# A change to a kernel

A Trainium2 kernel in raw Bass for eight cores. Each change is traced through the code before it is run; then its result is given, and at the end why.

## The inputs

From the reference program:

~~~python
kernel_name = 'mk_recurrent_d2_jaxref_r8_6f845b'
~~~

The reference program's inputs, by name, type and shape, before any split over the cores:

~~~text
L0_attn_x: float32 [4, 512, 256]
L0_attn_Wq: float32 [256, 256]
L0_attn_Wk: float32 [256, 256]
L0_attn_Wv: float32 [256, 256]
L0_attn_Wo: float32 [256, 256]
L0_attn_bo: float32 [256]
L0_ffn_gate_W_packed: int32 [2048, 128]
L0_ffn_gate_scales: float32 [2048, 8]
L0_ffn_up_W_packed: int32 [2048, 128]
L0_ffn_up_scales: float32 [2048, 8]
L0_ffn_down_W_packed: int32 [256, 1024]
L0_ffn_down_scales: float32 [256, 64]
L1_attn_w_q: float32 [256, 2048]
L1_attn_b_q: float32 [2048]
L1_attn_w_k: float32 [256, 2048]
L1_attn_b_k: float32 [2048]
L1_attn_w_v: float32 [256, 2048]
L1_attn_b_v: float32 [2048]
L1_attn_w_o: float32 [2048, 256]
L1_attn_b_o: float32 [256]
L1_ffn_gate_w: float32 [16, 256]
L1_ffn_expert_bias: float32 [16]
L1_ffn_w1: float32 [16, 256, 176]
L1_ffn_w2: float32 [16, 176, 256]
L1_ffn_w3: float32 [16, 256, 176]
L1_ffn_sw1: float32 [256, 352]
L1_ffn_sw2: float32 [352, 256]
L1_ffn_sw3: float32 [256, 352]
~~~

## The kernel

This version passes the check below. Parts that the changes do not touch are left out, as marked.

~~~python
from contextlib import ExitStack
import concourse.bass as bass
import numpy as np
from concourse import mybir
F32 = mybir.dt.float32
F16 = mybir.dt.float16
BF16 = mybir.dt.bfloat16
I32 = mybir.dt.int32
U16 = mybir.dt.uint16
U8 = mybir.dt.uint8
FP8 = mybir.dt.float8e3
ALU = mybir.AluOpType
ACT = mybir.ActivationFunctionType
AX = mybir.AxisListType
P = 128
B, T, D = 4, 512, 256
CORES = 8
SHARERS = CORES // B
NT = T // P
OWN = T // SHARERS
NO = OWN // P
DC = D // P
H0, HD0 = 16, 16
# ... lines 24 to 35 left out
STACK = 3 * HD0
ROWS = STACK + 2
SHIFT = 64.0
SHIFT_PAIR = float(np.full(2, SHIFT, np.float16).view(np.float32)[0])
VCOL, VLO, VPAD = 2 * HD0 + 1, HD0 + 1, 2 * HD0 + 2
KEYPLACE = {0: (0, 0, 0), 1: (1, 0, T), 3: (1, 3 * P, T + 3 * P), 2: (2, 0, 2 * T)}
PTW = 2 * T + 2 * P
ROWPLACE = {3: (0, 0), 2: (1, 0), 0: (1, 3 * P), 1: (2, 0)}
# ... lines 44 to 46 left out
    first = t // SHARERS * SHARERS * P + t % SHARERS
# ... lines 48 to 50 left out
        self.sem, self.n = sem, 0
# ... lines 52 to 56 left out
def split_product(pe, out, lhs, rhs, start, stop):
    mm = None
    n = len(lhs)
    for c in range(n):
        for i, (a, b) in enumerate(((0, 0), (0, 1), (1, 0))):
            mm = pe.matmul(out, lhs[c][a], rhs[c][b], start=start and c == 0 and i == 0,
                           stop=stop and c == n - 1 and i == 2, skip_group_check=True)
    return mm
# ... lines 65 to 68 left out
class LayerNorm:
    def __init__(self, nc, ctx, tag, x, xT, ident, eps_tile, banks, interleaved, xn, parts):
        sb = lambda n, s, d: ctx.enter_context(nc.sbuf_tensor(f"{n}_{tag}", s, d))
        sem = lambda n: ctx.enter_context(nc.semaphore(f"{n}_{tag}"))
        self.x, self.ident, self.banks, self.interleaved, self.xn, self.parts = x, ident, banks, interleaved, xn, parts
# ... lines 74 to 149 left out
        sb = lambda name, shape, dt, c=ctx: c.enter_context(nc.sbuf_tensor("s_" + name, shape, dt))
        stored = ctx.enter_context(nc.semaphore("output_stored"))
        x = sb("x", [P, NT, D], F32)
        xT = sb("xT", [P, 2, DC, T], F16)
        ident, ident_b = sb("ident", [P, P], F16), sb("ident_b", [P, P], BF16)
        zeros = sb("zeros", [P, P], F16)
        eps_tile = sb("eps", [P, 1], F32)
        mine = sb("mine", [P, SHARERS], F32)
        bqkv = [sb(f"b{n}1", [P, H1], F32) for n in "qkv"]
        psum = [ctx.enter_context(nc.psum_tensor(f"bank{i}", [P, 512], F32)) for i in range(8)]
# ... lines 160 to 171 left out
STAGE = 1024
HALF0 = MLP // 2
CODE_SCALE = 2.0 ** 14
GROUPS, SPREAD = 8, P // 8
LOADS = 2
class Fp4Buffers:
    def __init__(self, nc, ctx):
        sb = lambda n, s, d: ctx.enter_context(nc.sbuf_tensor("fp4_" + n, s, d))
        self.codes = [sb(f"codes{m}", [P, MLP], I32) for m in range(3)]
        self.scales = [[sb(f"scale_{n}{m}", [P, MLP], dt) for m in range(3)] for n, dt in (("hi", BF16), ("lo", F16))]
        self.packed = sb("packed", [P, 2, HALF0], U16)
        self.code, self.sign = sb("code", [P, 2, HALF0], U16), sb("sign", [P, 2, HALF0], U16)
        self.each = sb("each", [P, 3, P], F32)
        self.each_hi, self.each_lo = sb("each_hi", [P, 3, P], BF16), sb("each_lo", [P, 3, P], F16)
def layer0(nc, A, x, xT, mine, ident, ident_b, zeros, eps_tile, fp4, wqk1, wv1, bqkv, psum):
    SC = HD0 ** -0.5
    with ExitStack() as c:
        sb = lambda n, s, d, cc=c: cc.enter_context(nc.sbuf_tensor("b0_" + n, s, d))
        sem = lambda n: c.enter_context(nc.semaphore("b0_" + n))
# ... lines 191 to 193 left out
        wqkv = sb("wqkv", [P, 2, DC, 3 * D], F16)
# ... lines 195 to 199 left out
        qs, ks = sb("qs", [P, H0 // 2, T], F16), sb("ks", [P, H0 // 2, T], F16)
        vs = sb("vs", [P, NT, H0, VPAD], F16)
        nm = sb("nm", [P, 4, 2, 2, NT], F32)
        nmp = sb("nmp", [P, 4, 2, 2, 2, NT], F16)
        nmT = sb("nmT", [32, 4, P], F16)
        ex = sb("ex", [P, 2, PTW], F32)
        pT = sb("pT", [P, 2, 2, PTW], F16)
        g4 = sb("g4", [P, 4, T], F32)
        gsq, ga, gt, gb = (g4[:, i, :] for i in range(4))
# ... lines 209 to 220 stand in the diff
        early.close()
        o = sb("o", [P, NT, D], F32)
        orec, osum = sb("orec", [P, NT, 2], F32), sb("osum", [P, NT, 2, HD0], F32)
        oparts = sb("oparts", [P, 2, NT, P], F16)
        oT = sb("oT", [P, DC, 2, T], F16)
        flat = pT[:, :, :, :].rearrange("p a b w -> p (a b w)")
# ... lines 227 to 237 stand in the diff
        codes_loaded = [sem(f"codes_loaded{u}") for u in range(LOADS)]
        scales_loaded = [sem(f"scales_loaded{u}") for u in range(LOADS)]
# ... lines 240 to 247 stand in the diff
            sem(n) for n in ("st_mm", "exp_done", "p_hi", "p_lo", "av_mm", "o_read", "o_done"))
        o_lo, ot_mm, ot_done, wo_mm = (sem(n) for n in ("o_lo", "ot_mm", "ot_done", "wo_mm"))
        g_mm, u_mm, sq_r, ga_r, gt_r, gb_r, gp_r, h_hi, h_lo, d_mm = (
            sem(n) for n in ("g_mm", "u_mm", "sq", "ga", "gt", "gb", "gp", "h_hi", "h_lo", "d_mm"))
# ... lines 252 to 258 stand in the diff
        def piece_parts(i):
            w, m = pieces[i]
            cols = slice(0, STAGE)
            return (wqk1[:, m, 0, cols], wqk1[:, m, 1, cols]) if w == "wqk" else (wv1[:, 0, m, cols], wv1[:, 1, m, cols])
# ... lines 263 to 269 left out
        def w_target(u, nib):
            m, half = UNITS[u]
            cols = slice(half * HALF0, (half + 1) * HALF0)
            if m < 2:
                return wffn[m][:, 0, nib, cols], wffn[m][:, 1, nib, cols]
# ... lines 275 to 280 stand in the diff
        def hidden_lo(eng, s):
            eng.wait_ge(gp_r, s + 1)
            eng.wait_ge(h_hi, s + 1)
            eng.tensor_tensor(hT[:, s % 2, 1, :], gp[:, :], hT[:, s % 2, 0, :], ALU.subtract).then_inc(h_lo, 1)
# ... lines 285 to 288 left out
        def probs_hi(eng, h):
            eng.wait_ge(exp_done, 3 * h + 3)
            if h >= 2:
                eng.wait_ge(av_mm, h - 1)
            if h < P_HI_ON_ACT:
                ins = eng.activation(pT[:, h % 2, 0, :], ex[:, h % 2, :], ACT.Copy)
            else:
# ... lines 296 to 302 stand in the diff
        TURN_STEP = 14
        START_FILL = (14, 2, 7)
        NORM_FILL = 32
        with nc.Block() as block:
            @block.sync
            def _(sp):
# ... lines 309 to 311 left out
                def load_codes(u):
                    m, half = UNITS[u]
                    cols = slice(half * HALF0, (half + 1) * HALF0)
                    if u >= LOADS:
                        sp.wait_ge(codes_loaded[u % LOADS], 16 * (u // LOADS))
                    sp.dma_start(fp4.codes[m][:, cols], A[f"codes{m}"][:, cols]).then_inc(codes_loaded[u % LOADS], 16)
                def spread_scales(u):
                    m, half = UNITS[u]
                    cols = slice(half * HALF0, (half + 1) * HALF0)
                    if u >= LOADS:
                        sp.wait_ge(scales_loaded[u % LOADS], 32 * (u // LOADS))
# ... lines 323 to 346 stand in the diff
                        r = 64 * par + STACK
                        sp.dma_start(qs[r:r + 2, 2 * g:2 * g + 2, :].rearrange("a m (t q) -> a (m t) q", q=P),
                                     nmT[16 * par:16 * par + 16, g, :]).then_inc(nm_rows[g], 16)
# ... lines 350 to 372 stand in the diff
                maxima_in(1)
                maxima_in(2)
                sp.wait_ge(w_done, 4 * len(UNITS))
                sp.wait_ge(qkvo_lo, 4)
                for i, (w, m) in enumerate(pieces):
                    if i >= 2:
                        sp.wait_ge(a_lo[i % 2], i // 2)
                    sp.dma_start(stage[:, i % 2, :], A["wqk1" if w == "wqk" else "wv1"][
                        m * P:(m + 1) * P, 0:STAGE]).then_inc(a_loaded[i % 2], 16)
                    if i == 1:
                        maxima_in(3)
# ... lines 384 to 391 stand in the diff
                for m in (ident, ident_b, causal, causal_t, zeros):
                    pool.memset(m[:, :], 0.0).then_inc(made, 1)
                pool.wait_ge(made, 6)
                for m in (ident, ident_b):
                    pool.affine_select(out=m[:, :], in_=m[:, :], compare_op=ALU.not_equal, fill=1.0, base=0,
                                       pattern=[[-1, P]], channel_multiplier=1).then_inc(made, 1)
                for m, sign in ((causal[:, T - P:T], 1), (causal_t[:, :], -1)):
                    pool.affine_select(out=m, in_=m, compare_op=ALU.is_ge, fill=MASKED, base=0,
                                       pattern=[[-sign, P]], channel_multiplier=sign).then_inc(made, 1)
# ... lines 401 to 417 stand in the diff
                    h = s - 1
# ... lines 419 to 429 left out
            def _(pe):
                def fill(bank, n):
                    zeros4 = zeros[:, :].rearrange("p (a q) -> p a q", a=1).broadcast_to([P, NT, P])
                    for _ in range(n):
                        pe.matmul(bank[:, :].rearrange("p (a q) -> p a q", a=NT), zeros[:, :], zeros4, start=True, stop=True,
                                  skip_group_check=True)
# ... lines 436 to 448 stand in the diff
                            mm = pe.matmul(X[b][:, col:col + w], q[:, i * P:(i + 1) * P], k[:, 0:w], start=True,
                                           stop=True, skip_group_check=True)
                        mm.then_inc(m_mm, 1)
                def maxima_rows(g):
# ... lines 453 to 466 stand in the diff
                            col = KEYPLACE[kb][1]
                            w = T - kb * P
                            pe.matmul(X[b][:, col:col + w], ks[first:first + ROWS, row, kb * P:(kb + 1) * P],
                                      qs[first:first + ROWS, row, kb * P:T], start=n == 0, stop=False,
                                      skip_group_check=True)
                    for b in range(3):
                        for kb in BANKKEYS[b]:
                            col = KEYPLACE[kb][1]
                            mm = pe.matmul(X[b][:, col:col + P], ident_b[:, :], causal_t[:, :], start=False, stop=True,
                                           skip_group_check=True)
                        mm.then_inc(st_mm, 1)
                def weighted(h):
# ... lines 479 to 484 stand in the diff
                        pe.wait_ge(ot_done, 1)
                    for t in range(NT):
                        col = (t * 2 + h % 2) * VCOL
                        for kb in range(t + 1):
                            src = KEYPLACE[kb][2] + (t - kb) * P
                            for a, w in ((0, VCOL), (1, VLO)):
                                mm = pe.matmul(O[:, col:col + w], pT[:, h % 2, a, src:src + P], vs[:, kb, h, 0:w],
                                               start=kb == 0 and a == 0, stop=kb == t and a == 1, skip_group_check=True)
                    mm.then_inc(av_mm, 1)
                def hidden(m, s):
                    bank, done = ((GB, g_mm), (UB, u_mm))[m]
                    if s % 8 == 0:
# ... lines 497 to 502 stand in the diff
                def down(s, tiles):
                    if s % 8 == 0:
                        pe.wait_ge(w_done, 4 * ((s // 8) * 3 + 3))
                    pe.wait_ge(h_lo, s + 1)
                    for t in tiles:
                        mm = split_product(pe, FB[t // 2][:, (t % 2) * D:(t % 2 + 1) * D],
# ... lines 509 to 511 left out
                def output_turn(cc, pairs_read):
                    pe.wait_ge(o_lo, cc + 1)
                    pe.wait_ge(o_read, pairs_read)
                    for a in range(2):
                        for t in range(NT):
                            mm = pe.transpose(TURN[:, (a * NT + t) * P:(a * NT + t + 1) * P], oparts[:, a, t, :], ident[:, :])
                    mm.then_inc(ot_mm, 1)
                pe.wait_ge(made, 10)
                for j in range(2):
                    fill(FB[0], START_FILL[j])
                    ln.tensor(pe, j)
# ... lines 523 to 548 stand in the diff
                    late = h % 4 == 0 and f >= 0
                    if 0 <= h < H0 and not late:
# ... lines 551 to 553 left out
                    if s == H0 + 1:
# ... lines 555 to 562 stand in the diff
                        hidden(1, f)
# ... lines 564 to 600 left out
                    elif 0 <= f - 1 and s != TURN_STEP:
                        down(f - 1, range(NT))
            @block.scalar
# ... lines 604 to 610 stand in the diff
                def unit_pack(u):
                    m, half = UNITS[u]
                    act.wait_ge(codes_loaded[u % LOADS], 16 * (u // LOADS + 1))
                    if u >= 2:
                        act.wait_ge(code_ready, u - 1)
                    act.activation(fp4.packed[:, u % 2, :],
                                   fp4.codes[m][:, half * HALF0:(half + 1) * HALF0].bitcast(U8)[:, 0:4 * HALF0:4],
                                   ACT.Copy).then_inc(pack_done, 1)
# ... lines 619 to 625 left out
                act.activation(fp4.each[:, :, :], fp4.each[:, :, :], ACT.Copy, scale=CODE_SCALE).then_inc(each_split[0], 1)
                act.wait_ge(each_split[0], 1)
                act.activation(fp4.each_hi[:, :, :], fp4.each[:, :, :], ACT.Copy).then_inc(each_split[0], 1)
# ... lines 629 to 655 stand in the diff
                        if h >= 2:
                            act.wait_ge(p_lo, h - 1)
                        for b, (c0, c1) in enumerate(((0, T), (T, 2 * T), (2 * T, PTW))):
# ... lines 659 to 676 left out
                    for u in late_units(s - 1):
                        if u + 1 < len(UNITS):
                            unit_pack(u + 1)
                    for i in piece_steps(s):
# ... lines 681 to 686 stand in the diff
                            act.wait_ge(gb_r, f)
                        act.activation(gt, ga, ACT.Tanh, scale=GELU_K * GELU_C).then_inc(gt_r, 1)
# ... lines 689 to 702 left out
            def _(dve):
                done = Count(bits)
                def unit_bits(u):
                    byte = fp4.packed[:, u % 2, :]
                    dve.wait_ge(pack_done, u + 1)
                    if u:
                        dve.wait_ge(w_done, 4 * u)
                    for nib, (mask, up, sign, top) in enumerate(((0x07, 9, 0x08, 12), (0x70, 5, 0x80, 8))):
                        done(dve.tensor_scalar(fp4.code[:, nib, :], byte, mask, up, ALU.bitwise_and, ALU.logical_shift_left))
# ... lines 712 to 726 stand in the diff
                        dve.wait_ge(m_mm, 3 * h + b + 1)
                        for i in BANKROWS[b]:
                            col = ROWPLACE[i][1]
                            w = (i + 1) * P
                            ins = dve.tensor_tensor_reduce(out=masked[:, b * T + col:b * T + col + w], in0=X[b][:, col:col + w],
                                                           in1=causal[:, T - w:T], scale=-1.0, scalar=-MASKED,
                                                           op0=ALU.add, op1=ALU.min,
                                                           accum_out=nm[:, g, par, m, i:i + 1])
                        ins.then_inc(max_done, 1)
                    if h % 4 == 3:
                        flat = nm[:, g].rearrange("p r m t -> p r (m t)")
                        parts = nmp[:, g].rearrange("p r a m t -> p r a (m t)")
                        dve.wait_ge(max_done, 3 * h + 3)
                        done(dve.tensor_scalar(parts[:, :, 0, :], flat, 1.0 / SHIFT, None, ALU.mult))
                        done.wait(dve)
                        dve.scalar_tensor_tensor(out=parts[:, :, 1, :], in0=flat, scalar=1.0 / SHIFT, in1=parts[:, :, 0, :],
                                                 op0=ALU.mult, op1=ALU.subtract).then_inc(nmp_done, 1)
                o4 = O[:, 0:NT * 2 * VCOL].rearrange("p (t h e) -> p t h e", t=NT, e=VCOL)
                def output_begin(hp):
                    dve.wait_ge(av_mm, 2 * hp + 2)
# ... lines 747 to 754 stand in the diff
                    done.wait(dve)
                    dve.tensor_tensor(osum[:, :, :, :], osum[:, :, :, :], o4[:, :, :, VLO:VCOL], ALU.add).then_inc(o_read, 1)
# ... lines 757 to 760 left out
                def output_parts(cc):
# ... lines 762 to 764 left out
                    half = o[:, :, cc * P:(cc + 1) * P]
# ... lines 766 to 771 stand in the diff
                for j in range(2):
                    ln.vector_shift(dve, j)
                    ln.normalise(dve, j)
                ln.low(dve, 0)
# ... lines 776 to 795 stand in the diff
                        probs_hi(dve, h)
                    if s == H0 + 1:
                        output_begin(H0 // 2 - 1)
                    f = s - FLAG
                    if 0 <= f < NCH0:
# ... lines 801 to 803 left out
                        dve.scalar_tensor_tensor(out=ga, in0=gsq, scalar=1.0 / GELU_C, in1=GB[:, :],
                                                 op0=ALU.add, op1=ALU.mult).then_inc(ga_r, 1)
# ... lines 806 to 813 stand in the diff
                            dve.wait_ge(gp_r, f)
                        dve.scalar_tensor_tensor(out=gb, in0=gt, scalar=1.0, in1=GB[:, :],
                                                 op0=ALU.add, op1=ALU.mult).then_inc(gb_r, 1)
                        dve.wait_ge(u_mm, f + 1)
# ... lines 818 to 831 stand in the diff
                        output_parts(0)
                    if s == STEPS - 1:
# ... lines 834 to 843 stand in the diff
                def twice_silu(i):
# ... lines 845 to 872 left out
SHARE_ROWS = SHARE_LO + E + 1
# ... lines 874 to 879 left out
class Pieces:
    def __init__(self, nc, ctx, A, wqk, wv, wo, experts):
        sem = lambda n: ctx.enter_context(nc.semaphore(n))
        self.A, self.wqk, self.wv, self.wo, self.experts = A, wqk, wv, wo, experts
        self.stage = ctx.enter_context(nc.sbuf_tensor("s_stage_pieces", [P, 2, PIECE1], F32))
        self.loaded = [sem(f"piece_loaded{i}") for i in range(2)]
# ... lines 886 to 891 left out
        self.early = H1
# ... lines 893 to 895 left out
        kind, k = self.order[i][0:2]
        A, full = self.A, self.stage[:, i % 2, :]
        if kind in ("wqk", "wv"):
# ... lines 899 to 936 left out
    bank = psum[(0, 4)[m] + n % 2]
    for u, ch in enumerate(PAIRS[n]):
        mm = split_product(pe, bank[:, u * OWN:(u + 1) * OWN],
                           [[experts.w13[m][:, a, c2, ch * P:(ch + 1) * P] for a in range(2)] for c2 in range(DC)],
                           [[xo[:, a, c2, :] for a in range(2)] for c2 in range(DC)], True, True)
    return mm
def attention1(nc, A, xT, xo, mine, ident, ident_b, zeros, wqk, wv, wo, bqkv, experts, pieces, psum):
    SC = HD1 ** -0.5
    NI = H1
    KEYS = [BLOCK * (j + 1) for j in range(NO)]
    FILLS = (1, 0)
# ... lines 948 to 952 left out
    with ExitStack() as c:
        sb = lambda n, s, d: c.enter_context(nc.sbuf_tensor("a_" + n, s, d))
        sem = lambda n: c.enter_context(nc.semaphore("a_" + n))
# ... lines 956 to 965 left out
        idle = sb("idle", [P, 1], F32)
# ... lines 967 to 969 left out
        SB, TB, JB, AO, FB = psum[0:2], psum[2:4], psum[4:6], psum[6], psum[7]
# ... lines 971 to 973 left out
        LOGITS, TURN = AO[:, OWN:OWN + NO * E], AO[:, OWN:2 * OWN].bitcast(F16)
        LOGITS_STEP, SHARE_STEP = 2, 11
        wg32, wg = sb("wg32", [P, DC, E], F32), sb("wg", [P, 2, DC, E], F16)
        bias = sb("bias", [P, E], F32)
# ... lines 978 to 990 left out
        s_mm, biased, exp_done = sem("s_mm"), sem("bias_ready"), sem("exp_done")
# ... lines 992 to 995 left out
        made, mask_done = sem("made"), sem("mask_done")
# ... lines 997 to 1251 left out
                def maxima(n, f):
                    i = FILLS[f]
                    w = KEYS[i]
                    dve.wait_ge(s_mm, n * 2 + f + 1)
                    if n == 0:
                        dve.wait_ge(mask_done, 1)
                    if f == 0 and n >= 2:
                        dve.wait_ge(exp_done, n * 2 - 2)
                        dve.wait_ge(pn_lo, n - 1)
                    dve.tensor_tensor_reduce(out=ex[:, n % 2, PCOL[i]:PCOL[i] + w], in0=SB[f][:, 0:w],
                                             in1=unseen.rearrange("p a k -> p (a k)")[:, 2 * BLOCK - w:2 * BLOCK],
                                             scale=-SC, scalar=-MASKED, op0=ALU.add, op1=ALU.min,
                                             accum_out=nbias[:, n % 2, i:i + 1]).then_inc(biased, 1)
# ... lines 1265 to 1363 left out
        sb = lambda n, s, d: c.enter_context(nc.sbuf_tensor("m_" + n, s, d))
        sem = lambda n: c.enter_context(nc.semaphore("m_" + n))
# ... lines 1366 to 1369 left out
        GB, CB, UB, FB = psum[0:2], psum[2:4], psum[4:6], psum[6]
# ... lines 1371 to 1499 left out
        codes, scales = i[f"L0_ffn_{name}_W_packed"], i[f"L0_ffn_{name}_scales"]
# ... lines 1501 to 1552 left out
~~~

## The check

Each version is built for the chip and then run in the instruction-level simulator with its race detector on. The run must end, and the outputs must be finite and agree with the reference within bounds. A version can fail by a data race, a semaphore race, a deadlock, NaN or inf, wrong values, a read of memory that it has not written, or a refusal by the build. The simulator fills memory that was never written with NaN and refuses most reads of bytes that still belong to an earlier tile. The race detector takes semaphore waits and drains, with what follows from them, as order. Queue order serves between TensorE's matmuls and transposes, except in the row-tile case below; on another engine it does not order a compute instruction's write after an earlier compute instruction's read, whatever the distance. It also counts as data races, when nothing orders them, two engines on one PSUM bank and 32-partition quadrant, reads included; two matmuls from different row tiles of one tiling mode into one bank and quadrant; and two Pool instructions in which different Q7 cores both read or both write the same 16 partitions, the cores being counted from each operand's start partition. A wait on an engine's compute instruction covers its earlier compute instructions. Most reads of SBUF or PSUM bytes last written under another tensor's name are refused, padding included.

## Change 1, to the kernel above

~~~diff
--- before.py
+++ after.py
@@ -209,12 +209,14 @@
         et, eb = g4[:, 0:2, :], g4[:, 2:4, :]
         gp = sb("gp", [P, T], F32)
         idle = sb("idle", [P, 1], F32)
+        shift_rows = sb("shift_rows", [P, 2], F32)
         hT = sb("hT", [P, 2, 2, T], F16)
         early = ExitStack()
         qst = ex[:, :, :].rearrange("p a w -> p (a w)")[:, 0:DC * 3 * D].rearrange("p (c n) -> p c n", c=DC)
         ost = gp[:, :].rearrange("p (c n) -> p c n", c=DC)
         bost = stage[0:1, 0, 0:D]
         raw = sb("raw", [P, 2, 4, T], F16, early)
+        pick = sb("pick", [P, 2, 2, P // HD0, 4, HD0], F16, early)
         xn = hT[:, :, :, :].rearrange("p a b t -> p (a b t)").bitcast(F32).rearrange("p (j t d) -> p j t d", j=2, d=D)
         xn_parts = sb("xn_parts", [P, 2, 2, 2, DC, P], F16, early)
         ln = LayerNorm(nc, early, "ln0", x, xT, ident, eps_tile, psum[4:6], True, xn, xn_parts)
@@ -227,11 +229,13 @@
         xn1 = flat[:, 0:4 * T].bitcast(F32).rearrange("p (j t d) -> p j t d", j=2, d=D)
         parts1 = flat[:, 4 * T:8 * T].rearrange("p (j a t c q) -> p j a t c q", j=2, a=2, t=2, c=DC)
         ln1 = LayerNorm(nc, c, "ln1", x, xT, ident, eps_tile, psum[4:6], False, xn1, parts1)
-        scr = nc.dram_tensor("qk_stacks", [4, P // HD0, STACK, T], F16, kind="Internal").ap()
+        scr = nc.dram_tensor("qk_stacks", [2, P // HD0, STACK, T], F16, kind="Internal").ap()
         rows = [nc.dram_tensor(f"scale_rows_{n}", [3, GROUPS, MLP], dt, kind="Internal").ap()
                 for n, dt in (("hi", BF16), ("lo", F16))]
         X, O, GB, UB, FB = psum[0:3], psum[3], psum[4], psum[5], psum[6:8]
         TURN = O[:, :].bitcast(F16)
+        def nm_bank(g):
+            return TURN if g else FB[1][:, :].bitcast(F16)
         x_loaded = [sem(f"x_loaded{j}") for j in range(2)]
         qk_loaded, vo_loaded, biases, other, made = (
             sem(n) for n in ("qk_loaded", "vo_loaded", "biases_loaded", "other_loaded", "constants_made"))
@@ -240,8 +244,10 @@
         each_loaded, each_split, each_out = sem("each_loaded"), [sem(f"each_part{a}") for a in range(2)], sem("each_out")
         pack_done, bits, code_ready, w_done = sem("packed"), sem("bits"), sem("code_ready"), sem("w_done")
         qkvo_hi, qkvo_lo = sem("qkvo_hi"), sem("qkvo_lo")
-        qk_mm, raw_hi, raw_lo, v_mm, v_hi, v_lo = (sem(n) for n in ("qk_mm", "raw_hi", "raw_lo", "v_mm", "v_hi", "v_lo"))
-        spilled, stacked = [sem(f"spilled{i}") for i in range(4)], [sem(f"stacked{i}") for i in range(2)]
+        qkv_mm, qkv_hi, qkv_lo, picks_made, shift_made = (
+            sem(n) for n in ("qkv_mm", "qkv_hi", "qkv_lo", "picks_made", "shift_made"))
+        tile_mm, tile_on_dve, tile_on_act = (sem(n) for n in ("tile_mm", "tile_on_dve", "tile_on_act"))
+        spilled, stacked = [sem(f"spilled{i}") for i in range(2)], sem("stacked")
         m_mm, max_done, nmp_done, nm_mm, nmT_done = (sem(n) for n in ("m_mm", "max", "nm_parts", "nm_mm", "nmT"))
         nm_rows = [sem(f"nm_rows{g}") for g in range(4)]
         st_mm, exp_done, p_hi, p_lo, av_mm, o_read, o_done = (
@@ -252,7 +258,10 @@
         x_done = [sem(f"x_done{i}") for i in range(2)]
         e_t, e_q = (sem(n) for n in ("e_tanh", "e_q"))
         a_loaded, a_hi, a_lo = [sem(f"a_loaded{i}") for i in range(2)], sem("a_hi"), [sem(f"a_lo{i}") for i in range(2)]
-        CHUNK_ORDER = (0, 2, 1, 3)
+        O_, GB_, UB_, FB0_, FB1_ = psum[3:8]
+        QKV = [("chunk", 0, O_), ("chunk", 2, FB1_), ("chunk", 1, GB_), ("chunk", 3, UB_),
+               ("values", 0, FB0_), ("values", 1, O_)]
+        TILE_BANKS = (UB_, FB0_, O_, FB1_, GB_, UB_, FB0_, O_)
         UNITS = [(m, half) for half in range(2) for m in range(3)]
         pieces = [("wqk", m) for m in range(2 * DC)] + [("wv", m) for m in range(DC)]
         PIECES_FROM = 12
@@ -275,6 +284,17 @@
             v = wdown[:, :, :, :].rearrange("p a (j n) d -> p a n j d", n=2)
             j = slice(half * NCH0 // 4, (half + 1) * NCH0 // 4)
             return v[:, 0, nib, j, :], v[:, 1, nib, j, :]
+        def unit_weights(eng, u, nib):
+            m, half = UNITS[u]
+            cols = slice(half * HALF0, (half + 1) * HALF0)
+            eng.wait_ge(code_ready, u + 1)
+            eng.wait_ge(scales_loaded[u % LOADS], 32 * (u // LOADS + 1))
+            shaped = (lambda ap: ap) if m < 2 else (lambda ap: ap.rearrange("p (j d) -> p j d", d=D))
+            for a, target in enumerate(w_target(u, nib)):
+                eng.tensor_tensor(target, shaped(fp4.code[:, nib, :].bitcast(F16)), shaped(fp4.scales[a][m][:, cols]),
+                                  ALU.mult).then_inc(w_done, 1)
+        def maxima_heads(s):
+            return {0: (), 1: (4,), 2: (5, 6), 3: (7,)}.get(s, (s + LEAD,) if s + LEAD < H0 else ())
         def head_place(h):
             return h % 2 * 64, h // 2
         P_HI_ON_ACT = 12
@@ -296,7 +316,7 @@
                 ins = eng.tensor_copy(pT[:, h % 2, 0, :], ex[:, h % 2, :])
             ins.then_inc(p_hi, 1)
         def late_units(s):
-            return {0: [1], 1: [2], 4: [3], 6: [4], 8: [5]}.get(s, [])
+            return {1: [2], 4: [3], 6: [4], 8: [5]}.get(s, [])
         FLAG = 2
         LEAD = 4
         STEPS = NCH0 + FLAG + 1
@@ -323,24 +343,17 @@
                     for a in range(2):
                         src = rows[a][m][:, cols].rearrange("g (r n) -> g r n", r=1).broadcast_to([GROUPS, SPREAD, HALF0])
                         sp.dma_start(fp4.scales[a][m][:, cols], src).then_inc(scales_loaded[u % LOADS], 16)
-                def stack(half):
-                    for i in (2 * half, 2 * half + 1):
-                        ch = CHUNK_ORDER[i]
-                        sp.wait_ge(raw_hi, i + 1)
-                        for slot in ((0, 2), (0, 1))[ch // 2]:
-                            sp.dma_start(scr[ch][:, slot * HD0:(slot + 1) * HD0, :], raw[:, 0, ch, :]).then_inc(spilled[ch], 16)
-                        slot = (1, 2)[ch // 2]
-                        sp.wait_ge(raw_lo, i + 1)
-                        sp.dma_start(scr[ch][:, slot * HD0:(slot + 1) * HD0, :], raw[:, 1, ch, :]).then_inc(spilled[ch], 16)
-                    for i in (2 * half, 2 * half + 1):
-                        ch = CHUNK_ORDER[i]
-                        dst = (qs, ks)[ch // 2]
-                        sp.wait_ge(spilled[ch], 3 * 16)
-                        if half == 0 and ch // 2:
-                            sp.wait_ge(made, 13)
-                        for par in range(2):
-                            sp.dma_start(dst[64 * par:64 * par + STACK, half * 4:half * 4 + 4, :],
-                                         scr[ch].rearrange("(m par) r t -> par r m t", par=2)[par]).then_inc(stacked[half], 16)
+                def spill(i, a):
+                    sp.wait_ge((qkv_hi, qkv_lo)[a], 3 + i)
+                    for slot in (((0, 2), (0, 1))[i] if a == 0 else ((1,), (2,))[i]):
+                        sp.dma_start(scr[i][:, slot * HD0:(slot + 1) * HD0, :], raw[:, a, 2 * i + 1, :]).then_inc(spilled[i], 16)
+                def stack(i):
+                    sp.wait_ge(spilled[i], 3 * 16)
+                    if i:
+                        sp.wait_ge(made, 13)
+                    for par in range(2):
+                        sp.dma_start((qs, ks)[i][64 * par:64 * par + STACK, 4:8, :],
+                                     scr[i].rearrange("(m par) r t -> par r m t", par=2)[par]).then_inc(stacked, 16)
                 def maxima_in(g):
                     sp.wait_ge(nmT_done, g + 1)
                     for par in range(2):
@@ -350,23 +363,27 @@
                 sp.dma_start(fp4.each[:, :, :], A["scales"].rearrange("p (m n) -> p m n", m=3)).then_inc(each_loaded, 16)
                 w0 = A["wqkv0"].rearrange("(c p) n -> p c n", p=P)
                 sp.dma_start(qst[:, :, 0:2 * D], w0[:, :, 0:2 * D]).then_inc(qk_loaded, 16)
+                load_codes(0)
                 sp.dma_start(qst[:, :, 2 * D:3 * D], w0[:, :, 2 * D:3 * D]).then_inc(vo_loaded, 16)
-                sp.dma_start(ost, A["wo0"].rearrange("(c p) n -> p c n", p=P)).then_inc(vo_loaded, 16)
-                load_codes(0)
-                load_codes(1)
                 for a, part in enumerate((fp4.each_hi, fp4.each_lo)):
                     sp.wait_ge(each_split[a], 2 - a)
                     sp.dma_start(rows[a].rearrange("m g (s n) -> (g s) m n", n=P), part[:, :, :]).then_inc(each_out, 16)
                 sp.wait_ge(each_out, 32)
                 spread_scales(0)
+                sp.dma_start(ost, A["wo0"].rearrange("(c p) n -> p c n", p=P)).then_inc(other, 16)
                 sp.dma_start(mine[:, :], A["mine"]).then_inc(other, 16)
                 sp.dma_start(bost, A["bo0"]).then_inc(other, 16)
-                stack(0)
+                load_codes(1)
                 spread_scales(1)
                 load_codes(2)
+                for i in range(2):
+                    spill(i, 0)
+                maxima_in(0)
                 spread_scales(2)
-                stack(1)
-                maxima_in(0)
+                for i in range(2):
+                    spill(i, 1)
+                for i in range(2):
+                    stack(i)
                 for u in range(3, len(UNITS)):
                     load_codes(u)
                     spread_scales(u)
@@ -384,8 +401,7 @@
                 for dst, n in zip(bqkv, "qkv"):
                     sp.dma_start(dst[:, :], A[f"b{n}1"]).then_inc(biases, 16)
                 sp.wait_ge(biases, 3 * 16)
-                for half in range(2):
-                    sp.wait_ge(stacked[half], 4 * 16)
+                sp.wait_ge(stacked, 4 * 16)
             @block.gpsimd
             def _(pool):
                 pool.memset(eps_tile[:, :], EPS).then_inc(made, 1)
@@ -401,17 +417,24 @@
                 pool.memset(vs[:, :, :, HD0:VLO], 1.0).then_inc(made, 1)
                 for n, first in enumerate((32, 96)):
                     pool.wait_ge(made, 11 + n)
-                    pool.memset(ks[first:first + 32, :, :].bitcast(F32), SHIFT_PAIR).then_inc(made, 1)
+                    pool.memset(ks[first:first + 32, 4:8, :].bitcast(F32), SHIFT_PAIR).then_inc(made, 1)
                 pool.wait_ge(made, 13)
                 pool.memset(ones[:, :], 1.0).then_inc(made, 1)
+                pool.memset(pick[:, :, :, :, :, :], 0.0).then_inc(picks_made, 1)
+                pool.wait_ge(picks_made, 1)
+                by_head = ident[:, :].rearrange("p (h d) -> p h d", d=HD0)
+                for qk, a, slot in ((0, 0, 0), (0, 1, 1), (0, 0, 2), (1, 0, 0), (1, 0, 1), (1, 1, 2)):
+                    pool.tensor_copy(pick[:, qk, a, :, slot, :], by_head).then_inc(picks_made, 1)
                 pool.wait_ge(each_split[0], 2)
                 pool.tensor_tensor(fp4.each_lo[:, :, :], fp4.each[:, :, :], fp4.each_hi[:, :, :],
                                    ALU.subtract).then_inc(each_split[1], 1)
-                for i, (cols, loaded, count) in enumerate(((slice(0, 2 * D), qk_loaded, 16), (slice(2 * D, 3 * D), vo_loaded, 32))):
+                for i, (cols, loaded, count) in enumerate(((slice(0, 2 * D), qk_loaded, 16), (slice(2 * D, 3 * D), vo_loaded, 16))):
                     pool.wait_ge(loaded, count)
                     pool.wait_ge(qkvo_hi, i + 1)
                     pool.tensor_tensor(wqkv[:, 1, :, cols], qst[:, :, cols], wqkv[:, 0, :, cols],
                                        ALU.subtract).then_inc(qkvo_lo, 1)
+                for nib in range(2):
+                    unit_weights(pool, 0, nib)
                 pool.wait_ge(qkvo_hi, 3)
                 pool.tensor_tensor(wo[:, 1, :, :], ost, wo[:, 0, :, :], ALU.subtract).then_inc(qkvo_lo, 1)
                 for s in range(STEPS):
@@ -436,13 +459,17 @@
                 def maxima_scores(h):
                     first, row = head_place(h)
                     q, k = qs[first:first + STACK, row, :], ks[first:first + STACK, row, :]
-                    if h % 8 == 0:
-                        pe.wait_ge(stacked[h // 8], 4 * 16)
+                    if h < 8:
+                        pe.wait_ge(tile_on_dve, 1)
+                        pe.wait_ge(tile_on_act, 2 * (h // 2) + 1)
+                    elif h == 8:
+                        pe.wait_ge(stacked, 4 * 16)
+                    keys_behind = {4: 0, 5: 1, 6: 1}.get(h, h - LEAD - 1)
                     for b in range(3):
                         if h:
                             pe.wait_ge(max_done, 3 * (h - 1) + b + 1)
-                        if h > LEAD:
-                            pe.wait_ge(exp_done, 3 * (h - LEAD - 1) + b + 1)
+                        if keys_behind >= 0:
+                            pe.wait_ge(exp_done, 3 * keys_behind + b + 1)
                         for i in BANKROWS[b]:
                             col = ROWPLACE[i][1]
                             w = (i + 1) * P
@@ -453,14 +480,16 @@
                     pe.wait_ge(nmp_done, g + 1)
                     if g:
                         pe.wait_ge(o_read, 2 * g - 1)
-                    pe.transpose(TURN[0:32, 0:P], nmp[:, g].rearrange("p r a m t -> p (r a m t)"),
+                    else:
+                        pe.wait_ge(tile_on_act, 3)
+                    pe.transpose(nm_bank(g)[0:32, 0:P], nmp[:, g].rearrange("p r a m t -> p (r a m t)"),
                                  ident[:, :]).then_inc(nm_mm, 1)
                 def key_scores(h):
                     first, row = head_place(h)
                     if h % 4 == 0:
                         pe.wait_ge(nm_rows[h // 4], 32)
                     for b in range(3):
-                        pe.wait_ge(max_done, 3 * min(h + LEAD, H0 - 1) + b + 1)
+                        pe.wait_ge(max_done, 3 * (h + LEAD - 1 if h < 2 else min(h + LEAD, H0 - 1)) + b + 1)
                         if h + LEAD >= H0:
                             pe.wait_ge(exp_done, 3 * (h - 1) + b + 1)
                         for n, kb in enumerate(BANKKEYS[b]):
@@ -479,6 +508,8 @@
                     pe.wait_ge(p_lo, h + 1)
                     if h % 2 == 0 and h:
                         pe.wait_ge(o_read, h // 2)
+                    elif h == 0:
+                        pe.wait_ge(tile_on_act, 7)
                     if h % 4 in (0, 2):
                         pe.wait_ge(nmT_done, min((h + 2) // 4 + 1, 4))
                     if h + 2 == TURN_STEP:
@@ -497,6 +528,8 @@
                         pe.wait_ge(w_done, 4 * ((s // 8) * 3 + m + 1))
                     if s:
                         pe.wait_ge((gb_r, gp_r)[m], s)
+                    else:
+                        pe.wait_ge(tile_on_act, (4, 5)[m])
                     split_product(pe, bank[:, :],
                                   [[wffn[m][:, a, c2, s * P:(s + 1) * P] for a in range(2)] for c2 in range(DC)],
                                   [[xT[:, a, c2, :] for a in range(2)] for c2 in range(DC)], True, True).then_inc(done, 1)
@@ -523,26 +556,44 @@
                 fill(FB[0], START_FILL[2])
                 pe.wait_ge(qkvo_lo, 1)
                 ln.wait_copied(pe)
-                QB = (psum[0], psum[1], psum[2], psum[3])
-                for i, ch in enumerate(CHUNK_ORDER):
-                    col = (ch // 2) * D + (ch % 2) * P
-                    split_product(pe, QB[i][:, :],
-                                  [[wqkv[:, a, c2, col:col + P] for a in range(2)] for c2 in range(DC)],
-                                  [[xT[:, a, c2, :] for a in range(2)] for c2 in range(DC)], True, True).then_inc(qk_mm, 1)
-                pe.wait_ge(qkvo_lo, 2)
-                for t in range(NT):
-                    mm = split_product(pe, (GB, UB)[t // 2][:, (t % 2) * D:(t % 2 + 1) * D],
-                                       [[xT[:, a, c2, t * P:(t + 1) * P] for a in range(2)] for c2 in range(DC)],
-                                       [[wqkv[:, a, c2, 2 * D:3 * D] for a in range(2)] for c2 in range(DC)], True, True)
-                    if t % 2:
-                        mm.then_inc(v_mm, 1)
-                for f in range(2):
-                    pe.matmul(FB[f][:, :], zeros[:, :], xT[:, 0, 0, :], start=True, stop=False, skip_group_check=True)
-                pe.wait_ge(raw_lo, 4)
-                pe.wait_ge(v_lo, 2)
+                def projection(i):
+                    kind, n, bank = QKV[i]
+                    if i == 3:
+                        pe.wait_ge(tile_on_dve, 1)
+                    elif i > 3:
+                        pe.wait_ge(tile_on_act, i - 3)
+                    if kind == "values":
+                        for t in (2 * n, 2 * n + 1):
+                            mm = split_product(pe, bank[:, (t % 2) * D:(t % 2 + 1) * D],
+                                               [[xT[:, a, c2, t * P:(t + 1) * P] for a in range(2)] for c2 in range(DC)],
+                                               [[wqkv[:, a, c2, 2 * D:3 * D] for a in range(2)] for c2 in range(DC)], True, True)
+                    else:
+                        col = (n // 2) * D + (n % 2) * P
+                        mm = split_product(pe, bank[:, :],
+                                           [[wqkv[:, a, c2, col:col + P] for a in range(2)] for c2 in range(DC)],
+                                           [[xT[:, a, c2, :] for a in range(2)] for c2 in range(DC)], True, True)
+                    mm.then_inc(qkv_mm, 1)
+                def stack_tile(i):
+                    row, qk = i // 2, i % 2
+                    pe.wait_ge(qkv_lo, (1, 2, 2, 2, 3, 4, 5, 6)[i])
+                    for a in range(2):
+                        mm = pe.matmul(TILE_BANKS[i][:, :], pick[:, qk, a, 2 * row:2 * row + 2].rearrange("p h s d -> p (h s d)"),
+                                       raw[:, a, 2 * qk, :], start=a == 0, stop=a == 1, skip_group_check=True)
+                    mm.then_inc(tile_mm, 1)
+                for i in range(3):
+                    projection(i)
+                pe.wait_ge(picks_made, 7)
+                for i in range(4):
+                    stack_tile(i)
                 for h in range(LEAD):
                     maxima_scores(h)
+                    if h == 1:
+                        pe.wait_ge(qkvo_lo, 2)
+                    if h < 3:
+                        projection(3 + h)
                 maxima_rows(0)
+                for i in range(4, 8):
+                    stack_tile(i)
                 for s in range(STEPS):
                     h = s - 1
                     f = s - FLAG
@@ -555,8 +606,13 @@
                         weighted(h - 1)
                     if 0 <= h < H0 and late:
                         key_scores(h)
-                    if s + LEAD < H0:
-                        maxima_scores(s + LEAD)
+                    if s == 1:
+                        pe.wait_ge(tile_on_act, 6)
+                        pe.wait_ge(nmT_done, 1)
+                        for f2 in range(2):
+                            pe.matmul(FB[f2][:, :], zeros[:, :], xT[:, 0, 0, :], start=True, stop=False, skip_group_check=True)
+                    for m in maxima_heads(s):
+                        maxima_scores(m)
                     if s % 4 == 0 and 0 < s < H0:
                         maxima_rows(s // 4)
                     if 0 <= f < NCH0:
@@ -604,7 +660,7 @@
             def _(act):
                 def maxima_out(g):
                     act.wait_ge(nm_mm, g + 1)
-                    act.activation(nmT[:, g, :], TURN[0:32, 0:P], ACT.Copy).then_inc(nmT_done, 1)
+                    act.activation(nmT[:, g, :], nm_bank(g)[0:32, 0:P], ACT.Copy).then_inc(nmT_done, 1)
                 def piece_hi(i):
                     act.wait_ge(a_loaded[i % 2], 16 * (i // 2 + 1))
                     act.activation(piece_parts(i)[0], stage[:, i % 2, :], ACT.Copy).then_inc(a_hi, 1)
@@ -629,27 +685,44 @@
                 act.wait_ge(qk_loaded, 16)
                 act.activation(wqkv[:, 0, :, 0:2 * D], qst[:, :, 0:2 * D], ACT.Copy).then_inc(qkvo_hi, 1)
                 ln.copy_out(act, 0)
-                act.wait_ge(vo_loaded, 32)
+                unit_pack(0)
+                act.wait_ge(vo_loaded, 16)
                 act.activation(wqkv[:, 0, :, 2 * D:3 * D], qst[:, :, 2 * D:3 * D], ACT.Copy).then_inc(qkvo_hi, 1)
-                for i, ch in enumerate(CHUNK_ORDER):
-                    act.wait_ge(qk_mm, i + 1)
-                    act.activation(raw[:, 0, ch, :], psum[i][:, :], ACT.Copy,
-                                   scale=SC if ch < 2 else 1.0).then_inc(raw_hi, 1)
-                    if i == 2:
-                        unit_pack(0)
-                for i in range(2):
-                    act.wait_ge(v_mm, i + 1)
-                    act.activation(vs[:, 2 * i:2 * i + 2, :, 0:HD0],
-                                   (GB, UB)[i][:, :].rearrange("p (t h d) -> p t h d", t=2, d=HD0),
-                                   ACT.Copy).then_inc(v_hi, 1)
+                def projected_hi(i):
+                    kind, n, bank = QKV[i]
+                    act.wait_ge(qkv_mm, i + 1)
+                    if kind == "chunk":
+                        ins = act.activation(raw[:, 0, n, :], bank[:, :], ACT.Copy, scale=SC if n < 2 else 1.0)
+                    else:
+                        ins = act.activation(vs[:, 2 * n:2 * n + 2, :, 0:HD0],
+                                             bank[:, :].rearrange("p (t h d) -> p t h d", t=2, d=HD0), ACT.Copy)
+                    ins.then_inc(qkv_hi, 1)
+                def tile_out(i):
+                    row, qk = i // 2, i % 2
+                    act.wait_ge(tile_mm, i + 1)
+                    if qk:
+                        ins = act.activation(ks[:, row, :], TILE_BANKS[i][:, :], ACT.Identity, bias=shift_rows[:, 1:2])
+                    else:
+                        ins = act.activation(qs[:, row, :], TILE_BANKS[i][:, :], ACT.Copy)
+                    ins.then_inc(tile_on_act, 1)
+                for i in range(3):
+                    projected_hi(i)
+                act.wait_ge(shift_made, 2)
+                for i in range(1, 4):
+                    tile_out(i)
+                projected_hi(3)
                 unit_pack(1)
+                projected_hi(4)
+                act.wait_ge(other, 48)
                 act.activation(wo[:, 0, :, :], ost, ACT.Copy).then_inc(qkvo_hi, 1)
-                act.wait_ge(other, 32)
+                projected_hi(5)
                 act.activation(bo[:, 0, :], bost, ACT.Copy).then_inc(qkvo_hi, 1)
+                act.activation(idle[:, :], eps_tile[:, :], ACT.Exp)
+                maxima_out(0)
+                for i in range(4, 8):
+                    tile_out(i)
                 for k in range(SHARERS):
                     act.activation(own[:, k, :], ident[:, :], ACT.Copy, scale=mine[:, k:k + 1]).then_inc(qkvo_hi, 1)
-                act.activation(idle[:, :], eps_tile[:, :], ACT.Exp)
-                maxima_out(0)
                 for s in range(STEPS):
                     h = s - 1
                     if 0 <= h < H0:
@@ -681,6 +754,8 @@
                         piece_hi(i)
                     if 0 <= h < P_HI_ON_ACT:
                         probs_hi(act, h)
+                    if s == 1:
+                        unit_pack(2)
                     if 0 <= f < NCH0:
                         act.wait_ge(ga_r, f + 1)
                         if f:
@@ -712,15 +787,6 @@
                         done(dve.tensor_scalar(fp4.sign[:, nib, :], byte, sign, top, ALU.bitwise_and, ALU.logical_shift_left))
                     done.wait(dve)
                     dve.tensor_tensor(fp4.code[:, :, :], fp4.code[:, :, :], fp4.sign[:, :, :], ALU.bitwise_or).then_inc(code_ready, 1)
-                def unit_weights(u, nib):
-                    m, half = UNITS[u]
-                    cols = slice(half * HALF0, (half + 1) * HALF0)
-                    dve.wait_ge(code_ready, u + 1)
-                    dve.wait_ge(scales_loaded[u % LOADS], 32 * (u // LOADS + 1))
-                    shaped = (lambda ap: ap) if m < 2 else (lambda ap: ap.rearrange("p (j d) -> p j d", d=D))
-                    for a, target in enumerate(w_target(u, nib)):
-                        dve.tensor_tensor(target, shaped(fp4.code[:, nib, :].bitcast(F16)), shaped(fp4.scales[a][m][:, cols]),
-                                          ALU.mult).then_inc(w_done, 1)
                 def maxima(h):
                     g, par, m = h // 4, h % 2, h % 4 // 2
                     for b in range(3):
@@ -747,8 +813,8 @@
                     if hp:
                         dve.wait_ge(o_done, hp)
                     else:
-                        for ch in CHUNK_ORDER:
-                            dve.wait_ge(spilled[ch], 3 * 16)
+                        for i in range(2):
+                            dve.wait_ge(spilled[i], 3 * 16)
                     done(dve.reciprocal(orec[:, :, :], o4[:, :, :, HD0]))
                     done(dve.tensor_copy(osum[:, :, :, :], o4[:, :, :, 0:HD0]))
                 def output_end(hp):
@@ -766,6 +832,11 @@
                     done(dve.tensor_copy(oparts[:, 0], half))
                     done.wait(dve)
                     dve.tensor_tensor(oparts[:, 1], half, oparts[:, 0], ALU.subtract).then_inc(o_lo, 1)
+                dve.wait_ge(made, 8)
+                dve.tensor_reduce(out=shift_rows[:, 0:1], in_=ident[:, :].rearrange("p (b r) -> p b r", b=2)[:, :, STACK:P // 2],
+                                  op=ALU.add, axis=AX.XY).then_inc(shift_made, 1)
+                dve.wait_ge(shift_made, 1)
+                dve.tensor_scalar(shift_rows[:, 1:2], shift_rows[:, 0:1], SHIFT, None, ALU.mult).then_inc(shift_made, 1)
                 for j in range(2):
                     ln.vector_stats(dve, j, x_loaded[j], 16)
                     ln.vector_moments(dve, j)
@@ -776,20 +847,28 @@
                 ln.high(dve, 1)
                 ln.low(dve, 1)
                 ln.copy_out(dve, 1)
-                for i, ch in enumerate(CHUNK_ORDER):
-                    dve.wait_ge(raw_hi, i + 1)
-                    dve.scalar_tensor_tensor(out=raw[:, 1, ch, :], in0=psum[i][:, :], scalar=SC if ch < 2 else 1.0,
-                                             in1=raw[:, 0, ch, :], op0=ALU.mult, op1=ALU.subtract).then_inc(raw_lo, 1)
+                def projected_lo(i):
+                    kind, n, bank = QKV[i]
+                    dve.wait_ge(qkv_hi, i + 1)
+                    if kind == "chunk":
+                        ins = dve.scalar_tensor_tensor(out=raw[:, 1, n, :], in0=bank[:, :], scalar=SC if n < 2 else 1.0,
+                                                       in1=raw[:, 0, n, :], op0=ALU.mult, op1=ALU.subtract)
+                    else:
+                        tiles = slice(2 * n, 2 * n + 2)
+                        ins = dve.tensor_tensor(vs[:, tiles, :, VLO:VCOL],
+                                                bank[:, :].rearrange("p (t h d) -> p t h d", t=2, d=HD0),
+                                                vs[:, tiles, :, 0:HD0], ALU.subtract)
+                    ins.then_inc(qkv_lo, 1)
                 unit_bits(0)
                 for i in range(2):
-                    dve.wait_ge(v_hi, i + 1)
-                    dve.tensor_tensor(vs[:, 2 * i:2 * i + 2, :, VLO:VCOL],
-                                      (GB, UB)[i][:, :].rearrange("p (t h d) -> p t h d", t=2, d=HD0),
-                                      vs[:, 2 * i:2 * i + 2, :, 0:HD0], ALU.subtract).then_inc(v_lo, 1)
-                for nib in range(2):
-                    unit_weights(0, nib)
+                    projected_lo(i)
+                dve.wait_ge(tile_mm, 1)
+                dve.tensor_copy(qs[:, 0, :], TILE_BANKS[0][:, :]).then_inc(tile_on_dve, 1)
                 for h in range(LEAD):
                     maxima(h)
+                for i in range(2, 6):
+                    projected_lo(i)
+                unit_bits(1)
                 for s in range(STEPS):
                     h = s - 1
                     if P_HI_ON_ACT <= h < H0:
@@ -806,8 +885,11 @@
                     if s == H0 + 1:
                         output_end(H0 // 2 - 1)
                         output_parts(1)
-                    if s + LEAD < H0:
-                        maxima(s + LEAD)
+                    for m in maxima_heads(s):
+                        maxima(m)
+                    if s == 1:
+                        for nib in range(2):
+                            unit_weights(dve, 1, nib)
                     if 0 <= f < NCH0:
                         dve.wait_ge(gt_r, f + 1)
                         if f:
@@ -818,14 +900,16 @@
                         dve.wait_ge(gb_r, f + 1)
                         if f:
                             dve.wait_ge(h_lo, f)
+                        else:
+                            dve.wait_ge(qkvo_lo, 3)
                         dve.scalar_tensor_tensor(out=gp[:, :], in0=gb, scalar=0.5, in1=UB[:, :],
                                                  op0=ALU.mult, op1=ALU.mult).then_inc(gp_r, 1)
                     if 0 <= h - 1 < H0 - 1 and (h - 1) % 2:
                         output_begin((h - 1) // 2)
                         output_end((h - 1) // 2)
-                    if s == 1:
+                    if s == 3:
                         dve.wait_ge(qkvo_lo, 3)
-                        dve.wait_ge(other, 32)
+                        dve.wait_ge(other, 48)
                         dve.wait_ge(qkvo_hi, 4)
                         dve.tensor_tensor(bo[:, 1, :], bost, bo[:, 0, :], ALU.subtract).then_inc(qkvo_lo, 1)
                     if s == 10:
@@ -834,10 +918,10 @@
                         hidden_lo(dve, f - 1)
                         piece_lo(dve, len(pieces) - 1)
                     for u in late_units(s - 1):
-                        unit_weights(u, 1)
+                        unit_weights(dve, u, 1)
                     for u in late_units(s):
                         unit_bits(u)
-                        unit_weights(u, 0)
+                        unit_weights(dve, u, 0)
                     for i in piece_steps(s):
                         if i < len(pieces) - 1:
                             piece_lo(dve, i)
~~~

### Trace

1. The hunks in diff order.
- Buffers: `shift_rows` [P,2]; `pick` in `early`; `scr` falls to two planes; `nm_bank` moves group 0's transpose to FB1.
- Semaphores: twelve names go and eleven come.
- Tables: `QKV`, `TILE_BANKS`, `maxima_heads`. `unit_weights` becomes shared and `late_units` loses {0:[1]}.
- SP: `spill`/`stack` serve only chunks 1 and 3, and the loads are reordered.
- Pool: the `ks` memset covers rows 4:8, picks are built, and unit 0 weights move here.
- PE: projections and `stack_tile` interleave with maxima, with new bank waits.
- ACT: `projected_hi` and `tile_out`, plus moved packs.
- DVE: shift column, `projected_lo`, tile 0, unit 1, and bo parts at s=3.

2. Does a tile hold what the DRAM stack held? `pick` columns for one row are 2 heads × 4 slots × 16 = 128. Output partition 64·(h%2)+16·slot+d takes source partition 16h+d, as `by_head` gives. q gets hi, lo, hi; k gets hi, hi, lo. The old spills used slots (0,2)/(1) and (0,1)/(2), so they agree. Slot 3 is zero from the memset. Only one nonzero product falls on each output, so fp32 PSUM returns the fp16 value.

3. Shift rows. `ident[... STACK:P // 2]` summed over both halves is 1 on partitions 48-63 and 112-127, else 0; times 64 gives the bias. `ks` rows 0-3 thus have 64 on partitions 48, 49, 112, 113, as `SHIFT_PAIR` did. DVE waits `made` 8: eps 1, five memsets 6, ident 7, ident_b 8. ACT waits `shift_made` 2. The bias is an fp32 [P,1] operand, which ScalarE takes. `qs` partitions 48-49 are overwritten by `maxima_in` before `key_scores` reads them.

4. Bank reuse on PE, run by hand.
- Projections 0,1,2 go to O, FB1, GB, after `ln.wait_copied`.
- Tile 0 goes to UB (`qkv_lo` 1), tile 1 to FB0 (2), tile 2 to O (2, chunk 0 read), tile 3 to FB1 (2, chunk 2 read).
- Projection 3 in UB waits `tile_on_dve` 1; 4 in FB0 waits `tile_on_act` 1 (tile 1); 5 in O waits 2 (tile 2).
- `maxima_rows(0)` in FB1 waits 3 (tile 3).
- Tiles 4..7 in GB, UB, FB0, O wait `qkv_lo` 3,4,5,6, which are projections 2,3,4,5.
- `hidden(0,0)` waits 4, `hidden(1,0)` waits 5, `weighted(0)` waits 7, and the FB zero matmuls wait 6 and `nmT_done` 1.

Each count covers the bank's last reader, where there is one. `projected_lo` follows `qkv_hi`, so ACT and DVE read a projection's bank in turn. The Trainium skill's PSUM page makes any two engines on one bank and quadrant an error, reads included; these waits keep them apart.

5. Head operands. Heads 0,1 need tile 0 (DVE) and 1 (count 1); 2,3 need count 3; 4,5 count 5; 6,7 count 7. The formula `2 * (h // 2) + 1` gives 1,3,5,7. Head 8 waits `stacked` 64, from four DMAs.

6. X banks under the shifted maxima order. Before `key_scores(0)` the last maxima is head 3: wait 9+b+1, met. Head 4 at s=1 waits exp of 0. `key_scores(1)` waits head 4. Heads 5 and 6 at s=2 wait exp of 1. `key_scores(2)` waits head 6. Head 7 at s=3 waits exp of 2, and head 8 at s=4 exp of 3. At s=11 head 15 is issued; none follow.

7. Can two maxima in s=2 lock? `maxima_scores(6)` needs DVE's `maxima(5)`, which follows `ga`, which needs g_mm. `hidden(0, f)` is not printed, but only `hidden(1, f)` stands after the maxima, and the unprinted lines before the `s == H0 + 1` test have room for it. The printed lines force no cycle. DVE then runs both maxima with no other wait between them.

8. Prologue cycles. DVE's `projected_lo(5)` needs `qkv_hi` 6; ACT before it needs `other` 48. SP issues those three DMAs after `each_out`, which needs only ACT's and Pool's early splits. Projection 5 needs `qkvo_lo` 2: Pool waits `vo_loaded` 16, issued before the splits. `unit_pack(0)` needs codes 0, issued early. `unit_bits(1)` needs `w_done` 4 from Pool, which needs `code_ready` 1 and scales 0, both earlier. SP reaches `maxima_in(0)` after only `qkv_hi` 3 and 4. No cycle appears.

9. Weights across engines. Pool makes `w_done` 1..4; DVE overwrites `fp4.code` only after 4, and its own increments begin later, so `w_done` 4 and 8 have one meaning. `unit_pack(2)` at s=1 waits `code_ready` 1, protecting slot 0; the former late-unit call for it is gone, so it is packed once. Unit 2 finishes at s=2 and `down(0)` comes at s=3. Pool's operands are all in SBUF.

10. Removed waits. `vs` ones and made 13 formerly reached PE through `stacked`; now PE waits `picks_made` 7, and Pool waited `made` 13 first. `v_lo` is replaced by `qkv_lo` 6. `stack(1)` still waits `made` 13 before writing `ks` over the memset.

11. Reused memory. `o`, `osum` and others lie over `raw` and `pick`. DVE's first output write follows `av_mm` 2, hence PE's tile 7, and both `spilled` 48. `gp` holds `ost` until Pool's third `qkvo_lo`; the new wait of 3 before the first `gp` write covers this, and ACT's read is behind `qkvo_hi` 3. `ex` as `qst` is read before `qkvo_lo` 2, which PE waits on before `key_scores(0)`.

12. DRAM and spills. `qkv_hi` 3 and 4 are chunks 1 and 3, and `qkv_lo` likewise. Three DMAs make 48 before `stack` reads `scr`. Destinations are `qs`/`ks` rows 4-7, disjoint from the tiles. `maxima_in(0)` writes after tiles 0 and 2: PE waited on both before the transpose that leads to `nmT_done`. For group 1, tiles 4 and 6 precede the second `nmT_done` on ACT.

13. Space: `pick` adds 4096 B inside `early`, which the later buffers partly reuse, plus 8 B outside it. The total cannot be formed from the printed lines. Semaphores fall by one.

14. No fault found. The riskiest access is PE's reuse of O for projection 5, tile 7 and `weighted(0)`, closed by `tile_on_act` 2, `qkv_lo` 6 and `tile_on_act` 7. Remaining doubt lies in the space and in unprinted lines. The forecast is a pass.

Verdict before the run: it passes the check (chance of passing: 82 in 100).

### Result

The version passed the check. It also gave the right result on a Trainium2 chip.

## Why change 1 passed

A near version failed with a semaphore race:

~~~text
SemaphoreRace: Pool (I-167) waits for semaphore $153 b0_picks_made >= 1, which can be met by DVE (I-2097) (incremented it to 1) and also by Pool (I-165) (incremented it to 2): on hardware the wait may pass after either.
~~~

From that version to this one:

~~~diff
--- before.py
+++ after.py
@@ -245,5 +245,6 @@
         pack_done, bits, code_ready, w_done = sem("packed"), sem("bits"), sem("code_ready"), sem("w_done")
         qkvo_hi, qkvo_lo = sem("qkvo_hi"), sem("qkvo_lo")
-        qkv_mm, qkv_hi, qkv_lo, picks_made = (sem(n) for n in ("qkv_mm", "qkv_hi", "qkv_lo", "picks_made"))
+        qkv_mm, qkv_hi, qkv_lo, picks_made, shift_made = (
+            sem(n) for n in ("qkv_mm", "qkv_hi", "qkv_lo", "picks_made", "shift_made"))
         tile_mm, tile_on_dve, tile_on_act = (sem(n) for n in ("tile_mm", "tile_on_dve", "tile_on_act"))
         spilled, stacked = [sem(f"spilled{i}") for i in range(2)], sem("stacked")
@@ -707,5 +708,5 @@
                 for i in range(3):
                     projected_hi(i)
-                act.wait_ge(picks_made, 9)
+                act.wait_ge(shift_made, 2)
                 for i in range(1, 4):
                     tile_out(i)
@@ -834,7 +835,7 @@
                 dve.wait_ge(made, 8)
                 dve.tensor_reduce(out=shift_rows[:, 0:1], in_=ident[:, :].rearrange("p (b r) -> p b r", b=2)[:, :, STACK:P // 2],
-                                  op=ALU.add, axis=AX.XY).then_inc(picks_made, 1)
-                dve.wait_ge(picks_made, 8)
-                dve.tensor_scalar(shift_rows[:, 1:2], shift_rows[:, 0:1], SHIFT, None, ALU.mult).then_inc(picks_made, 1)
+                                  op=ALU.add, axis=AX.XY).then_inc(shift_made, 1)
+                dve.wait_ge(shift_made, 1)
+                dve.tensor_scalar(shift_rows[:, 1:2], shift_rows[:, 0:1], SHIFT, None, ALU.mult).then_inc(shift_made, 1)
                 for j in range(2):
                     ln.vector_stats(dve, j, x_loaded[j], 16)
@@ -900,4 +901,6 @@
                         if f:
                             dve.wait_ge(h_lo, f)
+                        else:
+                            dve.wait_ge(qkvo_lo, 3)
                         dve.scalar_tensor_tensor(out=gp[:, :], in0=gb, scalar=0.5, in1=UB[:, :],
                                                  op0=ALU.mult, op1=ALU.mult).then_inc(gp_r, 1)
~~~

The easiest break was the counting of the new constants. Pool raises `picks_made` from 0 to 7. Its own `pool.wait_ge(picks_made, 1)` must mean that the memset of `pick` is done before the six copies overwrite parts of it, and PE's `pe.wait_ge(picks_made, 7)` must mean that all six copies are done.

In the near version DVE's reduce and scale for `shift_rows` also incremented `picks_made`. DVE waits for `made` 8 only, so nothing ordered its first increment against Pool's memset. In the reported run DVE (I-2097) took the count to 1 and Pool (I-165) took it to 2, so Pool's wait could pass on DVE's increment. The message states the rule: a wait that either of two unordered increments can meet is a race. By the same count, PE's wait for 7 could have passed with one copy outstanding (not run).

This version gives DVE `shift_made`: the reduce makes 1, the scale waits for 1 and makes 2, and ACT waits for 2 before `tile_out` reads the bias. Each of the two semaphores now has one producing engine.

`w_done` still has two producers, but `unit_bits(1)` makes DVE wait for Pool's 4 before DVE's own increments. The other changed line, the `qkvo_lo` 3 wait before the first `gp` write, protects `ost`; the message says nothing of it.

The trace in hindsight. The forecast was right. Step 4's bank counts and step 11's `qkvo_lo` 3 wait close real risks. Step 3 notes ACT's wait on `shift_made` 2, but no step asks who else could increment `picks_made`, which is the near version's fault. Step 9 makes that kind of check for `w_done` alone.

Step 8 is false in "SP reaches `maxima_in(0)` after only `qkv_hi` 3 and 4": SP also waits on both `each_split` semaphores, `each_out` 32 and, in `load_codes(2)`, `codes_loaded[0]` 16. No cycle follows from these.

Step 7 rests on left-out lines for the place of `hidden(0, f)`. Step 13 could not form the space total. The result settles both: no deadlock occurred and the build accepted the kernel.

To carry over. When a change adds producers on a second engine, check for each semaphore they increment that every wait's count can be reached only by the intended increments; where a wait can be met by either of two unordered increments, separate semaphores cure it, or, as with `w_done`, an order that puts each increment a wait does not count after that wait or after the increments it counts.
